# A change to a kernel

A Trainium2 kernel in raw Bass. Each change is traced through the code before it is run; then its result is given, and at the end why.

## The inputs

From the reference program:

~~~python
kernel_name = 'mk_recurrent_d2_jaxref_r8_09fd78'
~~~

The reference program's inputs, by name, type and shape:

~~~text
L0_attn_x: float32 [8, 256, 256]
L0_attn_Wq: float32 [256, 256]
L0_attn_Wk: float32 [256, 64]
L0_attn_Wv: float32 [256, 64]
L0_attn_Wo: float32 [256, 256]
L0_ffn_norm_w: float32 [256]
L0_ffn_gate_w: float32 [16, 256]
L0_ffn_gate_b: float32 [16]
L0_ffn_w1: float32 [16, 512, 256]
L0_ffn_b1: float32 [16, 512]
L0_ffn_w2: float32 [16, 256, 256]
L0_ffn_b2: float32 [16, 256]
L1_attn_wq: float32 [256, 256]
L1_attn_wk: float32 [256, 256]
L1_attn_wv: float32 [256, 256]
L1_attn_wo: float32 [256, 256]
L1_ffn_wq_gate: int32 [704, 256]
L1_ffn_s_gate: float32 [704]
L1_ffn_wq_up: int32 [704, 256]
L1_ffn_s_up: float32 [704]
L1_ffn_wq_down: int32 [256, 704]
L1_ffn_s_down: float32 [256]
~~~

## The kernel

This version passes the check below. Parts that the changes do not touch are left out, as marked.

~~~python
from contextlib import ExitStack
import numpy as np
import concourse.bass as bass
from concourse import mybir
ALU = mybir.AluOpType
ACT = mybir.ActivationFunctionType
AX = mybir.AxisListType
F32 = mybir.dt.float32
F32R = mybir.dt.float32r
BF16 = mybir.dt.bfloat16
I32 = mybir.dt.int32
U32 = mybir.dt.uint32
P = 128
B, T, D = 8, 256, 256
QT = T // P
KC = D // P
NT = B * QT
H0, G0, HD0 = 32, 8, 8
H1, HD1 = 16, 16
E, TOPK, I = 16, 4, 256
BLOCKS = NT * TOPK + E - 1
BPB = 12
HID = 704
HC = (HID + P - 1) // P
ROWS = [min(P, HID - c * P) for c in range(HC)]
# ... lines 26 to 30 left out
def build(nc, a, out):
    tokens = nc.dram_tensor("expert_tokens", [BLOCKS * P, 1], U32).ap()
    t_rows = nc.dram_tensor("normed_rows", [NT * P, D], F32).ap()
    y_rows = nc.dram_tensor("expert_rows", [BLOCKS * P, D], F32).ap()
    s_rows = nc.dram_tensor("attention_rows", [(NT + QT) * P, D], F32).ap()
    with ExitStack() as ctx:
        def sb(name, shape, dt=F32):
            return ctx.enter_context(nc.sbuf_tensor(name, shape, dt))
# ... lines 39 to 46 left out
        m["slots"] = sb("slots", [P, NT + QT, TOPK], U32)
        m["gates"] = sb("gates", [P, NT, TOPK])
        m["block_expert"] = sb("block_expert", [1, BLOCKS], I32)
        m["block_tokens"] = sb("block_tokens", [P, BLOCKS], U32)
        m["token_no"] = sb("token_no", [P, NT], U32)
        m["w_qkv"] = sb("w_qkv", [P, KC, D + 2 * G0 * HD0])
        m["w_o"] = sb("w_o", [P, QT, D])
# ... lines 54 to 56 left out
        m["top"] = sb("top", [P, NT, 8])
        m["chosen"] = sb("chosen", [P, NT, E])
        m["row_of"] = sb("row_of", [P, NT, E])
        m["row_list"] = sb("row_list", [P, NT, 8])
        m["last_block"] = sb("last_block", [P, E])
# ... lines 62 to 67 stand in the diff
        layer1(nc, a, m, y_rows, s_rows, out)
def sems(nc, ctx, names):
    return {n: ctx.enter_context(nc.semaphore(n)) for n in names}
class Chain:
    def __init__(self, eng, sem, base=0):
        self.eng, self.sem, self.base, self.n = eng, sem, base, 0
    def then(self, ins):
        self.n += 1
        ins.then_inc(self.sem, 1)
        return ins
    def wait(self):
        self.eng.wait_ge(self.sem, self.base + self.n)
# ... lines 80 to 85 stand in the diff
    c.link(nc.vector.tensor_scalar(y.bitcast(I32), w.bitcast(I32), -1.0, float(0x5F3759DF), ALU.mult, ALU.add))
    for _ in range(4):
        c.link(nc.vector.tensor_tensor(w, y, y, ALU.mult))
        c.link(nc.vector.scalar_tensor_tensor(out=w, in0=w, scalar=-0.5, in1=v, op0=ALU.mult, op1=ALU.mult))
        c.link(nc.vector.scalar_tensor_tensor(out=y, in0=w, scalar=1.5, in1=y, op0=ALU.add, op1=ALU.mult))
def route(nc, a, m, tokens, t_rows):
    x, mr, bank = m["x"], m["mean_rstd"], m["bank"]
    CH = 4
    with ExitStack() as ctx:
        def sb(name, shape, dt=F32):
            return ctx.enter_context(nc.sbuf_tensor(name, shape, dt))
        x_in = [ctx.enter_context(nc.semaphore(f"x_in{c}")) for c in range(NT // CH)]
        s = sems(nc, ctx, "consts_in cleared vec t_made stored_even stored_odd t_turned t_cols logit_psum "
                          "mask_bf counted attention_in "
                          "pool_set dma_zero".split())
# ... lines 101 to 122 left out
        before = sb("before", [P, P], BF16)
# ... lines 124 to 128 left out
        zeros = sb("zeros", [BLOCKS, P], U32)
        block = ctx.enter_context(nc.Block())
        xv = a["x"].rearrange("b (i p) d -> p (b i) d", p=P)
        @block.sync
        def _(sp):
            for name in ("t_made", "t_cols", "vec", "stored_even", "stored_odd"):
                sp.sem_inc(s[name], 1)
            sp.sem_inc(s["t_turned"], 1 + 1)
# ... lines 137 to 147 left out
            for dst, src in constants:
                sp.dma_start(dst, src).then_inc(s["consts_in"], 16)
            for dst, src in ((m["w_qkv"][:], a["wqkv0"].rearrange("(c p) n -> p c n", p=P)),
                             (m["w_o"][:], a["wo0"].rearrange("(c p) n -> p c n", p=P)),
                             (m["cos"][:], a["cos"]), (m["sin"][:], a["sin"])):
                sp.dma_start(dst, src).then_inc(s["attention_in"], 16)
# ... lines 154 to 166 left out
        def _(pool):
            pool.memset(zeros[:], 0).then_inc(s["pool_set"], 1)
            nc.gpsimd.memset(m["kT"][:].rearrange("p h g t -> p (h g t)").bitcast(F32), 0.0)
            nc.gpsimd.memset(m["v"][:], 0.0).then_inc(s["cleared"], 1)
            pool.wait_ge(s["cleared"], 1)
# ... lines 172 to 178 left out
        def _(pe):
# ... lines 180 to 200 left out
        def _(act):
# ... lines 202 to 209 left out
        def _(dve):
# ... lines 211 to 255 left out
            c.link(dve.tensor_copy(marks[:, :, 0:TOPK], top[:, :, 0:TOPK]))
# ... lines 257 to 263 left out
            for n in range(NT):
                c.link(dve.tensor_tensor(cum[:, n + 1, :], cum[:, n, :], tot[:, n, :], ALU.add))
            c.link(dve.tensor_tensor(cmp[:], cum[:, NT, :].unsqueeze(2).broadcast_to([P, E, NT]),
                                     multiples[:].unsqueeze(1).broadcast_to([P, E, NT]), ALU.is_gt))
            c.link(dve.tensor_reduce(need[:], cmp[:], AX.X, ALU.add))
            c.link(dve.tensor_tensor(cmp[:], need[:].unsqueeze(1).broadcast_to([P, E, E]), upto[:], ALU.mult))
            c.link(dve.tensor_reduce(end[:], cmp[:], AX.X, ALU.add))
            c.link(dve.tensor_tensor(start[:], end[:], need[:], ALU.subtract))
            c.link(dve.tensor_scalar(start[:], start[:], float(P), 1.0, ALU.mult, ALU.add))
            c.link(dve.tensor_tensor(where[:].rearrange("p n e -> p (n e)"), bank[2][:, 0:NT * E],
                                     cum[:, 0:NT, :].rearrange("p n e -> p (n e)"), ALU.add))
            c.link(dve.tensor_tensor(where[:], where[:], start[:].unsqueeze(1).broadcast_to([P, NT, E]), ALU.add))
# ... lines 276 to 279 left out
            dve.tensor_scalar(m["slots"][:, 0:NT, :], best[:, :, 0:TOPK], -1.0, None, ALU.add).then_inc(s["counted"], 2)
CONSTS = 13
def weave(attention, other, steps):
    tick, attending, beside = 0, True, True
    while attending or beside:
        if attending:
            attending = next(attention, "end") != "end"
        for _ in range(steps.get(tick, 0) if attending else 1):
            beside = beside and next(other, "end") != "end"
        tick += 1
def batches(eng, batch):
# ... lines 291 to 294 left out
    batch(B - 1, done, done // 2, BLOCKS - done)
def layer0(nc, a, m, tokens, t_rows, y_rows, s_rows):
# ... lines 297 to 305 left out
    with ExitStack() as ctx:
        def sb(name, shape, dt=F32):
            return ctx.enter_context(nc.sbuf_tensor(name, shape, dt))
        counts = ("xn_made xn_turned xn_cols qkv_psum rot v_made stacked q_turned q_cols k_turned k_cols "
                          "row_scores row_max max_turned max_rows shift_even shift_odd key_scores probs ctx_psum ctx_out "
                          "ctx_turned ctx_norm norm_steps s_psum s_made s_stored "
# ... lines 312 to 322 stand in the diff
        xn = sb("xn", [P, QT, D])
        xnT = sb("xnT", [P, KC, T])
        t1 = sb("rot_a", [P, ROT])
        t2 = sb("rot_b", [P, ROT])
        qT = sb("qT", [P, HJ, T], F32R)
        kT, v = m["kT"], m["v"]
# ... lines 329 to 331 left out
        ended = sb("ended", [1, BLOCKS, E])
        expert_no = sb("expert_no", [1, BLOCKS])
# ... lines 334 to 336 left out
        qs = shared[:, 0:2048].rearrange("p (i n) -> p i n", i=QT)
        ks = shared[:, 2048:2560].rearrange("p (i n) -> p i n", i=QT)
# ... lines 339 to 348 left out
        gate = sb("gate", [P, I])
        lin = sb("lin", [P, I])
        tanh = sb("tanh", [P, I])
        actd = sb("actd", [P, I])
        actT = sb("actT", [P, KC * P])
        y = sb("y", [P, D])
        back = sb("back", [BLOCKS, P], U32)
        back_f = sb("back_f", [BLOCKS, P])
        block = ctx.enter_context(nc.Block())
        @block.sync
        def _(sp):
            for name in counts:
                sp.sem_inc(s[name], 1)
# ... lines 362 to 365 left out
            for k in range(KC):
                sp.dma_start(w1[:, k, :], a["w1"][k * P:(k + 1) * P, :]).then_inc(s["experts_in"], 16)
            sp.wait_ge(s["parts"], 3)
            for k in range(KC):
                sp.dma_start(w2[:, k, :], a["w2"][k * P:(k + 1) * P, :]).then_inc(s["experts_in"], 16)
            def batch(b, first, pairs, blocks):
                def attention():
# ... lines 373 to 378 left out
                    for _ in range(33):
# ... lines 380 to 383 left out
                    for g in range(G0):
                        if 1 <= g < G0 - 1:
                            send_shift(g + 1)
                        for _ in range(4):
                            yield
                    for _ in range(4):
                        yield
                    sp.wait_ge(s["s_made"], 1 + b + 1)
                    sp.dma_start(s_rows.rearrange("(n p) d -> p n d", p=P)[:, bass.ds(b * QT, QT), :],
                                 s_sb[:]).then_inc(s["s_stored"], 16)
                    yield
                def experts():
                    yield
                    for k in range(blocks + 1 if blocks else 0):
# ... lines 398 to 403 left out
                        if k >= 1:
                            sp.wait_ge(s["y_made"], 1 + first + k)
                            sp.dma_start(y_rows[bass.ds((first + k - 1) * P, P), :], y[:]).then_inc(s["y_stored"], 16)
# ... lines 407 to 412 left out
            sp.wait_ge(s["y_stored"], 1 + 16 * BLOCKS)
        @block.gpsimd
        def _(pool):
            def gather(n, u):
                nc.gpsimd.tensor_copy(rows_no[:, u:u + 1], m["block_tokens"][:, bass.ds(n, 1)]).then_inc(s["picked"], 1)
                pool.wait_ge(s["picked"], 1 + 2 * n + 2)
                nc.gpsimd.tensor_tensor(carrier[:, 1:2], carrier[:, 0:1], carrier[:, 0:1], ALU.add).then_inc(s["picked"], 1)
                nc.gpsimd.indirect_dma_start(rows_in[:, u, :], None, t_rows,
                                             bass.IndirectOffsetOnAxis(rows_no[:, u:u + 1], 0)).then_inc(gathered[u], 16)
# ... lines 422 to 424 left out
            for n in range(NT):
                for k in range(TOPK):
                    pool.indirect_dma_start(tokens, bass.IndirectOffsetOnAxis(m["slots"][:, n, k:k + 1], 0),
                                            m["token_no"][:, n:n + 1], None).then_inc(s["scattered"], 16)
            pool.wait_ge(s["scattered"], 16 * NT * TOPK)
            pool.dma_start(back[:], tokens.rearrange("(n p) o -> n (p o)", p=P)).then_inc(s["tokens_back"], 16)
            pool.wait_ge(s["blocks_known"], 1)
            gather(0, 0)
            gather(1, 1)
            def batch(first, pairs, blocks, ahead):
                for k in range(blocks):
                    if k + 2 < blocks + ahead:
                        pool.wait_ge(s["rows_turned"], 1 + (first + k) + 1)
                        pool.wait_ge(gathered[k % 2], 16 * (pairs + k // 2 + 1))
                        gather(first + k + 2, k % 2)
            with pool.Fori(0, B - 2) as b:
                batch(b * BPB, b * (BPB // 2), BPB, 2)
            done = (B - 2) * BPB
# ... lines 443 to 448 stand in the diff
            def batch(b, first, pairs, blocks):
                def attention():
                    yield
                    pe.wait_ge(s["xn_made"], 1 + QT * b + QT)
# ... lines 453 to 461 left out
                    for i in range(QT):
                        for k in range(KC):
                            ins = pe.matmul(C[i][:, 0:QKV], xnT[:, k, i * P:(i + 1) * P], w_qkv[:, k, :],
# ... lines 465 to 469 left out
                    for f in range(4):
                        if f == 0:
                            pe.wait_ge(s["stacked"], 1 + 2 * b + 2)
                        for c in range(2):
                            for i in range(QT):
                                ins = pe.transpose(RING[f][:, (c * QT + i) * P:(c * QT + i + 1) * P],
                                                   qs[:, i, (2 * f + c) * P:(2 * f + c + 1) * P], m["ident"][:])
# ... lines 477 to 479 left out
                    for h in range(2):
                        for i in range(QT):
                            ins = pe.transpose(MISC[:, (h * QT + i) * P:(h * QT + i + 1) * P],
                                               ks[:, i, h * P:(h + 1) * P], m["ident"][:])
# ... lines 484 to 487 left out
                    for f in range(ROW_FILLS):
# ... lines 489 to 492 left out
                        if u == 0:
                            pe.matmul(o[:], qT[:, hj, 0:P], kT[:, hj // 4, :, 0:P], start=True, stop=False)
                            ins = pe.matmul(o[:], m["ident_bf"][:], m["row_mask"][:].unsqueeze(1).broadcast_to([P, 4, P]),
                                            start=False, stop=True)
                        else:
                            pe.matmul(o[:], qT[:, hj, P:T], kT[:, hj // 4, 2 * u - 2:2 * u, :], start=True, stop=False)
# ... lines 499 to 564 left out
                    if blocks == 0:
                        pe.wait_ge(s["tokens_f"], 1)
                        pe.transpose(TB[:, 0:BLOCKS], back_f[:], m["ident"][0:BLOCKS, 0:BLOCKS]).then_inc(s["tokens_turned"], 1)
# ... lines 568 to 619 left out
        def _(act):
            def batch(b, first, pairs, blocks):
                def attention():
# ... lines 623 to 644 left out
                    for g in range(G0):
                        for u in range(3):
# ... lines 647 to 650 left out
                            if u < 2:
                                dst = p0[:, g % 2, 2 * u:2 * u + 2, :].rearrange("p j q -> p (j q)")
                            else:
                                dst = p1[:, g % 2, :, :].rearrange("p j q -> p (j q)")
                            act.activation(dst, S[f % 2][:], ACT.Exp, scale=float(HD0) ** -0.5).then_inc(s["probs"], 1)
# ... lines 656 to 672 left out
                def experts():
# ... lines 674 to 681 left out
                    for k in range(blocks + 1 if blocks else 0):
# ... lines 683 to 697 left out
                        if k >= 1:
                            act.wait_ge(s["y_psum"], 1 + n)
                            act.wait_ge(s["y_stored"], 1 + 16 * (n - 1))
# ... lines 701 to 705 left out
        def _(dve):
            V = nc.vector
            def split_bias():
                dve.wait_ge(s["weights_in"], 16 * 4)
                b12, left, half = w2[:, 0, 0:768], w2[:, 0, 768:1536], w2[:, 0, 1536:1920].bitcast(BF16)
                V.tensor_copy(bias[:], b12).then_inc(s["parts"], 1)
                dve.wait_ge(s["parts"], 1)
# ... lines 713 to 716 left out
                V.tensor_copy(bias[32:64, :], half[32:64, :]).then_inc(s["parts"], 1)
                V.tensor_tensor(bias[64:96, :], left[64:96, :], half[64:96, :], ALU.subtract).then_inc(s["parts"], 1)
# ... lines 719 to 738 left out
            def batch(b, first, pairs, blocks):
# ... lines 740 to 766 left out
                def normalise(n):
# ... lines 768 to 771 left out
                    dst = cx[:, i, h * P:(h + 1) * P].rearrange("p (g j d) -> p j g d", g=4, j=4)
# ... lines 773 to 775 left out
                def attention():
# ... lines 777 to 794 left out
                    for g in range(2, 4):
                        r = slice(32 * g, 32 * g + 32)
                        V.tensor_copy(kT[r, :, g, :], MISC[r, :].rearrange("p (h t) -> p h t", h=2)).then_inc(s["k_cols"], 1)
                    yield
                    for f in range(ROW_FILLS):
# ... lines 800 to 804 left out
                        if u == 0:
                            dst, src = heads[:, 0, h, :, j], o[:].rearrange("p (g t) -> p g t", g=4)
                        else:
                            dst, src = heads[:, 1, h, 2 * u - 2:2 * u, j], o[:].rearrange("p (g t) -> p g t", g=2)
                        V.tensor_reduce(dst, src, AX.X, ALU.max, negate=True).then_inc(s["row_max"], 1)
# ... lines 810 to 831 left out
                    if first_batch:
                        dve.wait_ge(s["tokens_back"], 16)
                        V.tensor_copy(back_f[:], back[:]).then_inc(s["tokens_f"], 1)
                        dve.wait_ge(s["tokens_turned"], 1)
                        V.tensor_copy(m["block_tokens"][:], TB[:, 0:BLOCKS]).then_inc(s["blocks_known"], 1)
                    yield
                def experts():
                    yield
                    for k in range(blocks + 1 if blocks else 0):
                        n = first + k
                        if k < blocks:
                            dve.wait_ge(s["hidden"], 1 + n + 1)
                            dve.wait_ge(s["acted"], 1 + n)
                            V.tensor_scalar(gate[:], HB[:, 0:I], LIMIT, None, ALU.min).then_inc(s["gate_in"], 1)
                            V.tensor_scalar(lin[:], HB[:, I:2 * I], LIMIT, -LIMIT, ALU.min, ALU.max).then_inc(s["lin_in"], 1)
                            dve.wait_ge(s["lin_in"], 1 + n + 1)
                            V.tensor_scalar(lin[:], lin[:], 1.0, 0.5, ALU.add, ALU.mult).then_inc(s["lin_scaled"], 1)
# ... lines 849 to 851 left out
                        if k < blocks:
                            dve.wait_ge(s["tanh_done"], 1 + n + 1)
                            dve.wait_ge(s["act_turned"], 1 + n)
                            V.scalar_tensor_tensor(out=actd[:], in0=tanh[:], scalar=1.0, in1=gate[:],
                                                   op0=ALU.add, op1=ALU.mult).then_inc(s["mid"], 1)
# ... lines 857 to 863 left out
                assert c.n == STEPS, c.n
            batches(dve, batch)
def beside(attention, head, at):
    for tick, _ in enumerate(attention):
        if tick in at:
            next(head, None)
        yield
    assert next(head, None) is None
def layer1(nc, a, m, y_rows, s_rows, out):
# ... lines 873 to 879 left out
    CHOICES = QT * TOPK
    with ExitStack() as ctx:
        def sb(name, shape, dt=F32):
            return ctx.enter_context(nc.sbuf_tensor(name, shape, dt))
        counts = ("s_in picked1 head_steps steps1 f_made f_tanh x_made xn_made1 xn_turned1 xn_cols1 qk_psum v_psum "
                          "v_cols high_parts stacked1 q_turned1 q_cols1 k_turned1 k_low k_high row_scores1 row_max1 max_turned1 "
# ... lines 886 to 908 stand in the diff
        carrier = sb("carrier", [P, 2])
        ready = sb("ready", [P, 2])
# ... lines 911 to 918 stand in the diff
        nmax = sb("nmax1", [P, QT, H1])
        nmaxT = sb("nmaxT1", [H1, 3 * P], F32R)
        p0 = sb("p0_1", [P, 2, 4, T])
        p1 = sb("p1_1", [P, 2, 4, P])
        ctx_sb = sb("ctx_sb1", [P, 2, T])
# ... lines 924 to 930 left out
        down = sb("down", [P, QT, D])
        dtanh = sb("dtanh", [P, QT, D])
        dout = sb("dout", [P, QT, D])
        block = ctx.enter_context(nc.Block())
        @block.sync
# ... lines 936 to 952 stand in the diff
            rd = raw[:].rearrange("p c n -> p (c n)")
            for c in range(HC - 1):
                sp.dma_start(rd[:, c * D:(c + 1) * D], a["w_down"][c * P:(c + 1) * P, :]).then_inc(s["ffn_in"], 16)
            sp.wait_ge(s["cast"], 3)
            sp.dma_start(rd[0:ROWS[-1], 0:D], a["w_down"][(HC - 1) * P:, :]).then_inc(s["ffn_in"], 16)
            def next_rows(b):
                sp.wait_ge(s["x_made"], 1 + QT * b + QT)
                sp.dma_start(s0[:], sv[:, bass.ds(b * QT + QT, QT), :]).then_inc(s["s_in"], 16)
            def batch(b, last):
                def attention():
# ... lines 963 to 968 left out
                    for _ in range(26):
# ... lines 970 to 973 left out
                    for g in range(GROUPS):
                        if 1 <= g < GROUPS - 1:
                            send_shift(g + 1)
                        for _ in range(4):
                            yield
                    for _ in range(4):
# ... lines 980 to 984 left out
                    sp.dma_start(ov[:, bass.ds(b * QT, QT), :], dout[:]).then_inc(s["stored"], 16)
                    yield
                for _ in attention():
# ... lines 988 to 993 left out
            sp.wait_ge(s["s_in"], 1 + 16 * (B + 1))
        @block.gpsimd
        def _(pool):
            pool.memset(ready[:], 0.0).then_inc(s["picked1"], 1)
            pool.wait_ge(s["picked1"], 1 + 1)
# ... lines 999 to 1021 stand in the diff
                pool.wait_ge(s["f_made"], 1 + QT * b)
# ... lines 1023 to 1029 stand in the diff
                    yield
                    yield
                    pe.wait_ge(s["xn_made1"], 1 + QT * b + QT)
                    pe.wait_ge(s["s_made1"], 1 + b)
                    for k in range(KC):
# ... lines 1035 to 1041 left out
                    for i in range(QT):
                        for k in range(KC):
                            ins = pe.matmul(C[i][:], xnT[:, k, i * P:(i + 1) * P], w_qkv[:, k, 0:2 * D],
                                            start=(k == 0), stop=(k == KC - 1))
                        ins.then_inc(s["qk_psum"], 1)
                    for i in range(QT):
                        for k in range(KC):
                            ins = pe.matmul(MISC[:, i * D:(i + 1) * D], xnT[:, k, i * P:(i + 1) * P], w_qkv[:, k, 2 * D:],
# ... lines 1050 to 1055 left out
                    for f_ in range(8):
                        src = qs if f_ < 4 else ks
# ... lines 1058 to 1061 left out
                        for c in range(2):
                            for i in range(QT):
                                j = 2 * (f_ % 4) + c
                                ins = pe.transpose(RING[f_ % 4][:, (c * QT + i) * P:(c * QT + i + 1) * P],
                                                   src[:, i, j * P:(j + 1) * P], m["ident"][:])
# ... lines 1067 to 1070 left out
                    for f_ in range(ROW_FILLS):
# ... lines 1072 to 1074 left out
                        if f_ < GROUPS:
                            for c in range(2):
                                j = 2 * f_ + c
                                pe.matmul(o[:, c * T:(c + 1) * T], qT[:, j, 0:P], kT[:, j, :, 0:P], start=True, stop=False)
                                ins = pe.matmul(o[:, c * T:(c + 1) * T], m["ident_bf"][:],
                                                m["row_mask"][:].unsqueeze(1).broadcast_to([P, 2, P]), start=False, stop=True)
                        else:
                            j = f_ - GROUPS
                            pe.matmul(o[:], qT[:, j, P:T], kT[:, j, :, :], start=True, stop=False)
# ... lines 1084 to 1159 left out
                def feed_forward():
                    for c in range(HC + 2):
                        if c < HC:
                            r = ROWS[c]
                            if c == 0:
                                pe.wait_ge(s["xn_cols1"], 1 + b + 1)
                                pe.wait_ge(s["cast"], 4)
                            pe.wait_ge(s["hid_made"], 1 + HC * b + max(c - 1, 0))
# ... lines 1168 to 1172 left out
                        if c >= 2:
                            d_ = c - 2
                            r = ROWS[d_]
                            pe.wait_ge(s["hid_made"], 1 + HC * b + d_ + 1)
# ... lines 1177 to 1189 left out
        def _(act):
            def head(b):
                yield
                for i in range(QT):
                    act.wait_ge(s["f_made"], 1 + QT * b + i + 1)
                    act.activation(ft[:, i, :], f[:, i, :], ACT.Tanh, scale=0.5).then_inc(s["f_tanh"], 1)
                yield
            def batch(b, last):
                def attention():
# ... lines 1199 to 1210 left out
                    parts = "p (n r c d) -> p n r c d"
# ... lines 1212 to 1223 left out
                    for f_ in range(4):
                        act.wait_ge(s["k_turned1"], 1 + 4 * b + f_ + 1)
                        act.activation(kT[0:64, 2 * f_:2 * f_ + 2, 0, :], RING[f_ % 4][0:64, :].rearrange("p (c t) -> p c t", c=2),
                                       ACT.Copy).then_inc(s["k_low"], 1)
                        yield
                    for _ in range(ROW_FILLS + 1):
# ... lines 1230 to 1234 left out
                    for g in range(GROUPS):
                        for u in range(3):
# ... lines 1237 to 1240 left out
                            dst = (p0[:, g % 2, 2 * u:2 * u + 2, :] if u < 2 else p1[:, g % 2, :, :])
                            act.activation(dst.rearrange("p j q -> p (j q)"), S[f_ % 2][:], ACT.Exp,
                                           scale=float(HD1) ** -0.5).then_inc(s["probs1"], 1)
# ... lines 1244 to 1261 left out
                def feed_forward():
                    for c in range(HC):
                        r = ROWS[c]
                        if c == 0:
                            act.wait_ge(s["scales"], 4)
                        act.wait_ge(s["hid_psum"], 1 + HC * b + c + 1)
                        act.wait_ge(s["hid_mid"], 1 + HC * b + max(c - 1, 0))
# ... lines 1269 to 1273 left out
                weave(attention() if last else beside(attention(), head(b + 1), HEAD_AT), feed_forward(), FFN_AT)
            for _ in head(0):
                pass
            with act.Fori(0, B - 1) as b:
                batch(b, False)
            batch(B - 1, True)
# ... lines 1280 to 1296 stand in the diff
                                           ALU.subtract, ALU.mult))
                for k in range(TOPK):
                    c.wait()
                    for i in range(QT):
                        ins = V.scalar_tensor_tensor(out=f[:, i, :], in0=rows[:, i * TOPK + k, :],
                                                     scalar=m["gates"][:, bass.ds(b * QT + i, 1), k], in1=f[:, i, :],
                                                     op0=ALU.mult, op1=ALU.add)
                        if k < TOPK - 1:
                            c.then(ins)
# ... lines 1306 to 1311 stand in the diff
                                                  op0=ALU.add, op1=ALU.mult))
                c.wait()
                for i in range(QT):
                    c.then(V.scalar_tensor_tensor(out=ft[:, i, :], in0=ft[:, i, :], scalar=0.5, in1=s0[:, i, :],
                                                  op0=ALU.mult, op1=ALU.mult))
                c.wait()
                for i in range(QT):
                    V.tensor_tensor(xs[i], xs[i], ft[:, i, :], ALU.add).then_inc(s["x_made"], 1)
# ... lines 1320 to 1329 left out
                c.link(V.tensor_scalar(ve[:], mv[:, 1, :], EPS, None, ALU.add))
# ... lines 1331 to 1336 left out
                assert c.n == HEAD, c.n
            def batch(b, last):
                c = Chain(dve, s["steps1"], 1 + b * STEPS)
                xs = [x[:, bass.ds(b * QT + i, 1), :].rearrange("p o d -> p (o d)") for i in range(QT)]
                def normalise(g):
                    dve.wait_ge(s["ctx_turned1"], 1 + GROUPS * b + g + 1)
                    o = MISC[:, 0:T].rearrange("p (i j r) -> p i j r", i=QT, j=4)
                    c.link(V.reciprocal(rec[:], o[:, :, :, HD1]))
                    V.tensor_tensor(cx[:, :, 64 * g:64 * g + 64].rearrange("p i (j d) -> p i j d", j=4), o[:, :, :, 0:HD1],
                                    rec[:].unsqueeze(3).broadcast_to([P, QT, 4, HD1]), ALU.mult).then_inc(s["ctx_norm1"], 1)
                def attention():
                    for _ in range(4):
                        yield
                    for i in range(QT):
                        dve.wait_ge(s["qk_psum"], 1 + QT * b + i + 1)
                        q = C[i][:, 0:D].rearrange("p (n o d) -> p n o d", o=1, d=HD1).broadcast_to([P, H1, 2, HD1])
                        k = C[i][:, D:2 * D].rearrange("p (n o d) -> p n o d", o=1, d=HD1).broadcast_to([P, H1, 2, HD1])
                        q4 = qs[:, i, :].rearrange("p (n r c d) -> p n r c d", r=2, c=2, d=HD1)
                        k4 = ks[:, i, :].rearrange("p (n r c d) -> p n r c d", r=2, c=2, d=HD1)
# ... lines 1356 to 1365 left out
                    for _ in range(4):
                        yield
                    for f_ in range(4):
                        dve.wait_ge(s["k_turned1"], 1 + 4 * b + f_ + 1)
                        V.tensor_copy(kT[64:P, 2 * f_:2 * f_ + 2, 1, :],
                                      RING[f_ % 4][64:P, :].rearrange("p (c t) -> p c t", c=2)).then_inc(s["k_high"], 1)
                        yield
                    for f_ in range(ROW_FILLS):
                        dve.wait_ge(s["row_scores1"], 1 + ROW_FILLS * b + f_ + 1)
                        o = RING[f_ % 4]
                        if f_ < GROUPS:
                            dst, src = nmax[:, 0, 4 * f_:4 * f_ + 4], o[:].rearrange("p (g t) -> p g t", g=4)
                        else:
                            j = f_ - GROUPS
                            dst, src = nmax[:, 1, 2 * j:2 * j + 2], o[:].rearrange("p (g t) -> p g t", g=2)
                        V.tensor_reduce(dst, src, AX.X, ALU.max, negate=True).then_inc(s["row_max1"], 1)
# ... lines 1382 to 1388 left out
                    for g in range(GROUPS):
                        for _ in range(3):
# ... lines 1391 to 1400 left out
                    for i in range(QT):
                        if i == 0:
                            dve.wait_ge(s["down_psum"], 1 + HC * b + HC)
                        V.tensor_tensor(down[:, i, :], DOWN[:, i * D:(i + 1) * D], s_down[:], ALU.mult).then_inc(s["down_made"], 1)
                    yield
                    for i in range(QT):
                        dve.wait_ge(s["out_tanh"], 1 + QT * b + i + 1)
                        V.scalar_tensor_tensor(out=dtanh[:, i, :], in0=dtanh[:, i, :], scalar=1.0, in1=down[:, i, :],
                                               op0=ALU.add, op1=ALU.mult).then_inc(s["out_mid"], 1)
# ... lines 1410 to 1416 left out
                    for i in range(QT):
                        V.tensor_tensor(dout[:, i, :], xs[i], dtanh[:, i, :], ALU.add).then_inc(s["out_made"], 1)
                    yield
                def feed_forward():
                    yield
                    for c_ in range(HC):
                        r = ROWS[c_]
                        HB = HIDDEN[c_ % 2]
                        dve.wait_ge(s["hid_tanh"], 1 + HC * b + c_ + 1)
                        dve.wait_ge(s["hid_made"], 1 + HC * b + c_)
                        V.scalar_tensor_tensor(out=hmid[0:r, :], in0=htanh[0:r, c_ % 2, :], scalar=1.0, in1=HB[0:r, 0:T],
                                               op0=ALU.add, op1=ALU.mult).then_inc(s["hid_mid"], 1)
                        dve.wait_ge(s["hid_mid"], 1 + HC * b + c_ + 1)
                        if c_ >= 2:
                            dve.wait_ge(s["down_psum"], 1 + HC * b + c_ - 1)
                        else:
                            dve.wait_ge(s["down_psum"], 1 + HC * b)
                        V.scalar_tensor_tensor(out=hid[0:r, c_ % 2, :], in0=HB[0:r, T:2 * T], scalar=s_both[0:r, c_:c_ + 1],
                                               in1=hmid[0:r, :], op0=ALU.mult, op1=ALU.mult).then_inc(s["hid_made"], 1)
                        yield
# ... lines 1437 to 1443 stand in the diff
            V.scalar_tensor_tensor(out=s_both[:, 0:full], in0=s_gate[:, 0:full], scalar=0.5, in1=s_up[:, 0:full],
                                   op0=ALU.mult, op1=ALU.mult).then_inc(s["scales"], 1)
            V.scalar_tensor_tensor(out=s_both[0:ROWS[-1], full:], in0=s_gate[0:ROWS[-1], full:], scalar=0.5,
                                   in1=s_up[0:ROWS[-1], full:], op0=ALU.mult, op1=ALU.mult).then_inc(s["scales"], 1)
            dve.wait_ge(s["scales"], 2)
            V.tensor_scalar(s_gate[:, 0:full], s_gate[:, 0:full], 0.5, None, ALU.mult).then_inc(s["scales"], 1)
            V.tensor_scalar(s_gate[0:ROWS[-1], full:], s_gate[0:ROWS[-1], full:], 0.5, None, ALU.mult).then_inc(s["scales"], 1)
# ... lines 1451 to 1453 left out
def constants():
# ... lines 1455 to 1467 left out
    return {
# ... lines 1469 to 1474 left out
        "block_no": np.arange(BLOCKS, dtype=np.float32)[None],
# ... lines 1476 to 1480 left out
def layout(inputs):
    g = {k: np.asarray(v) for k, v in inputs.items()}
    wq = g["L0_attn_Wq"].reshape(D, 2, 4, 4, HD0).transpose(0, 1, 3, 2, 4).reshape(D, D)
    full = HID // P * P
    w1 = g["L0_ffn_w1"]
    return {
# ... lines 1487 to 1490 left out
        "w1": w1.reshape(E, I, 2, D).transpose(3, 0, 2, 1).reshape(D, E * 2 * I),
        "w2": g["L0_ffn_w2"].transpose(2, 0, 1).reshape(I, E * D),
        "b12": np.concatenate([g["L0_ffn_b1"].reshape(E, I, 2).transpose(0, 2, 1).reshape(E, 2 * I),
                               g["L0_ffn_b2"]], 1),
        "wqkv1": np.concatenate([g["L1_attn_wq"].T, g["L1_attn_wk"].T, g["L1_attn_wv"].T], 1),
        "wo1": g["L1_attn_wo"].T,
        "w_gate": g["L1_ffn_wq_gate"].T, "w_up": g["L1_ffn_wq_up"].T, "w_down": g["L1_ffn_wq_down"].T,
        **{name + end: part for name in ("s_gate", "s_up") for end, part in (
            ("", g["L1_ffn_" + name][:full].reshape(-1, P).T), ("_rest", g["L1_ffn_" + name][full:, None]))},
# ... lines 1500 to 1514 left out
~~~

## The check

Each version is built for the chip and then run in the instruction-level simulator with its race detector on. The run must end, and the outputs must be finite and agree with the reference within bounds. A version can fail by a data race, a semaphore race, a deadlock, NaN or inf, wrong values, a read of memory that it has not written, or a refusal by the build. The simulator fills memory that was never written with NaN and refuses most reads of bytes that still belong to an earlier tile. The race detector takes semaphore waits and drains, with what follows from them, as order. Queue order serves between TensorE's matmuls and transposes, except in the row-tile case below; on another engine it does not order a compute instruction's write after an earlier compute instruction's read, whatever the distance. It also counts as data races, when nothing orders them, two engines on one PSUM bank and 32-partition quadrant, reads included; two matmuls from different row tiles of one tiling mode into one bank and quadrant; and two Pool instructions in which different Q7 cores both read or both write the same 16 partitions, the cores being counted from each operand's start partition. A wait on an engine's compute instruction covers its earlier compute instructions. Most reads of SBUF or PSUM bytes last written under another tensor's name are refused, padding included.

## Change 1, to the kernel above

~~~diff
--- before.py
+++ after.py
@@ -62,6 +62,7 @@
         m["block_no"] = sb("block_no", [1, BLOCKS])
         m["kT"] = sb("kT", [P, 2, 4, T], F32R)
         m["v"] = sb("v", [P, QT, G0, 32])
+        m["large"] = sb("large", [P, KC * E * 2 * I])
         m["bank"] = [ctx.enter_context(nc.psum_tensor(f"bank{i}", [P, 512], F32)) for i in range(8)]
         route(nc, a, m, tokens, t_rows)
         layer0(nc, a, m, tokens, t_rows, y_rows, s_rows)
@@ -80,6 +81,16 @@
     def link(self, ins):
         self.then(ins)
         self.wait()
+def layer1_data(m):
+    parts, at = {}, 0
+    for name, rows, columns in (("rows", QT * TOPK, D), ("s0", QT, D), ("w_qkv", KC, 3 * D), ("w_o", KC, D),
+                                ("raw", KC, HID), ("w_gate", KC, HID), ("w_up", KC, HID), ("w_down", HC, D),
+                                ("qs", QT, 4 * D), ("ks", QT, 4 * D), ("f", QT, D), ("ft", QT, D)):
+        parts[name] = m["large"][:, at:at + rows * columns].rearrange("p (r c) -> p r c", r=rows)
+        at += rows * columns
+    assert at <= KC * E * 2 * I
+    parts["raw"] = parts["raw"].bitcast(I32)
+    return parts
 RSQRT_STEPS = 14
 def rsqrt(nc, c, v, y, w):
     c.link(nc.vector.tensor_single_scalar(w.bitcast(I32), v.bitcast(I32), 1, ALU.logical_shift_right))
@@ -312,11 +323,11 @@
                           "picked rows_turned rows_cols hidden gate_in lin_in tanh_done lin_scaled mid acted "
                           "act_turned act_cols y_psum y_made y_stored").split()
         s = sems(nc, ctx, ["weights_in", "experts_in", "parts", "set", "bias_steps", "gate_steps", "exp_in", "exp_out", "experts_known", "gathered_even", "gathered_odd",
-                          "scattered", "tokens_back", "tokens_f", "tokens_turned", "blocks_known"] + counts)
+                          "scattered", "layer1_in", "tokens_back", "tokens_f", "tokens_turned", "blocks_known"] + counts)
         gathered = [s["gathered_even"], s["gathered_odd"]]
         w_qkv, w_o, cos, sin = m["w_qkv"], m["w_o"], m["cos"], m["sin"]
         shift_in = [s["shift_even"], s["shift_odd"]]
-        w1 = sb("w1", [P, KC, E * 2 * I])
+        w1 = m["large"][:].rearrange("p (k n) -> p k n", k=KC)
         w2 = sb("w2", [P, KC, E * D])
         pick = sb("pick", [P, E * P], BF16)
         bias = sb("bias", [P, 2 * I + D], BF16)
@@ -443,6 +454,15 @@
             batch(done, done // 2, BLOCKS - done, 0)
             pool.wait_ge(gathered[0], 16 * ((BLOCKS + 1) // 2))
             pool.wait_ge(gathered[1], 16 * (BLOCKS // 2))
+            pool.wait_ge(s["y_stored"], 1 + 16 * BLOCKS)
+            coming = layer1_data(m)
+            for i in range(QT):
+                for k in range(TOPK):
+                    pool.indirect_dma_start(coming["rows"][:, i * TOPK + k, :], None, y_rows,
+                                            bass.IndirectOffsetOnAxis(m["slots"][:, i, k:k + 1], 0)).then_inc(s["layer1_in"], 16)
+            for dst, src in (("w_qkv", "wqkv1"), ("w_o", "wo1"), ("raw", "w_gate")):
+                pool.dma_start(coming[dst], a[src].rearrange("(c p) n -> p c n", p=P)).then_inc(s["layer1_in"], 16)
+            pool.wait_ge(s["layer1_in"], 16 * (QT * TOPK + 3))
         @block.tensor
         def _(pe):
             pe.wait_ge(s["weights_in"], 16 * 4)
@@ -886,23 +906,16 @@
                           "max_rows1 shift_even1 shift_odd1 key_scores1 probs1 ctx_psum1 ctx_out1 ctx_turned1 ctx_norm1 "
                           "cx_turned cx_cols s_psum1 s_made1 "
                           "hid_psum hid_tanh hid_mid hid_made down_psum down_made out_tanh out_mid out_made stored").split()
-        s = sems(nc, ctx, ["attn_in", "ffn_in", "cleared", "cast", "scales", "scales_in", "rows_in1"] + counts)
+        s = sems(nc, ctx, ["counts_set", "ffn_in", "cleared", "cast", "scales", "scales_in", "rows_in1"] + counts)
         shift_in = [s["shift_even1"], s["shift_odd1"]]
-        w_qkv = sb("w_qkv1", [P, KC, 3 * D])
-        w_o = sb("w_o1", [P, KC, D])
-        raw = sb("raw", [P, KC, HID], I32)
-        w_gate = sb("w_gate1", [P, KC, HID])
-        w_up = sb("w_up1", [P, KC, HID])
-        w_down = sb("w_down1", [P, HC, D])
+        data = layer1_data(m)
+        w_qkv, w_o, raw, w_gate, w_up, w_down, s0, rows, f, ft, qs, ks = (
+            data[n] for n in "w_qkv w_o raw w_gate w_up w_down s0 rows f ft qs ks".split())
         s_gate = sb("s_gate", [P, HC])
         s_up = sb("s_up", [P, HC])
         s_both = sb("s_both", [P, HC])
         s_down = sb("s_down", [P, D])
-        s0 = sb("s0", [P, QT, D])
         rows_no = sb("rows_no1", [P, CHOICES], U32)
-        rows = sb("rows1", [P, CHOICES, D])
-        f = sb("f", [P, QT, D])
-        ft = sb("ft", [P, QT, D])
         stats = sb("stats1", [P, QT, 6])
         mv = sb("mv", [P, 2, QT])
         ve = sb("ve1", [P, QT])
@@ -911,8 +924,6 @@
         w2 = sb("w_2", [P, QT])
         xn = sb("xn1", [P, QT, D])
         xnT = sb("xnT1", [P, KC, T])
-        qs = sb("qs1", [P, QT, 4 * D])
-        ks = sb("ks1", [P, QT, 4 * D])
         qT = sb("qT1", [P, PAIRS, T], F32R)
         kT = sb("kT1", [P, PAIRS, 2, T], F32R)
         v = sb("v1", [P, QT, H1, 32])
@@ -936,17 +947,15 @@
         def _(sp):
             for name in counts:
                 sp.sem_inc(s[name], 1)
+            sp.sem_inc(s["counts_set"], 1)
             sv = s_rows.rearrange("(n p) d -> p n d", p=P)
             ov = out.rearrange("b (i p) d -> p (b i) d", p=P)
             sp.dma_start(s0[:], sv[:, 0:QT, :]).then_inc(s["s_in"], 16)
-            sp.dma_start(w_qkv[:], a["wqkv1"].rearrange("(c p) n -> p c n", p=P)).then_inc(s["attn_in"], 16)
-            sp.dma_start(w_o[:], a["wo1"].rearrange("(c p) n -> p c n", p=P)).then_inc(s["attn_in"], 16)
             full = HID // P
             for name, dst in (("s_gate", s_gate), ("s_up", s_up)):
                 sp.dma_start(dst[:, 0:full], a[name]).then_inc(s["scales_in"], 16)
                 sp.dma_start(dst[0:ROWS[-1], full:], a[name + "_rest"]).then_inc(s["scales_in"], 16)
             sp.dma_start(s_down[:], a["s_down"].partition_broadcast(P)).then_inc(s["scales_in"], 16)
-            sp.dma_start(raw[:], a["w_gate"].rearrange("(c p) n -> p c n", p=P)).then_inc(s["ffn_in"], 16)
             sp.wait_ge(s["cast"], 1)
             sp.dma_start(raw[:], a["w_up"].rearrange("(c p) n -> p c n", p=P)).then_inc(s["ffn_in"], 16)
             sp.wait_ge(s["cast"], 2)
@@ -999,23 +1008,25 @@
             def gather_rows(b):
                 nc.gpsimd.tensor_copy(rows_no[:], m["slots"][:, bass.ds(b * QT, QT), :].rearrange("p i k -> p (i k)")
                                       ).then_inc(s["picked1"], 1)
-                pool.wait_ge(s["picked1"], 1 + 2 * b + 2)
+                pool.wait_ge(s["picked1"], 1 + 2 * b)
                 nc.gpsimd.tensor_tensor(ready[:, 1:2], ready[:, 0:1], ready[:, 0:1], ALU.add).then_inc(s["picked1"], 1)
                 for c in range(CHOICES):
                     nc.gpsimd.indirect_dma_start(rows[:, c, :], None, y_rows,
                                                  bass.IndirectOffsetOnAxis(rows_no[:, c:c + 1], 0)).then_inc(s["rows_in1"], 16)
-                pool.wait_ge(s["rows_in1"], 16 * CHOICES * (b + 1))
-            gather_rows(0)
+                pool.wait_ge(s["rows_in1"], 16 * CHOICES * b)
+            pool.memset(kT[:].rearrange("p h g t -> p (h g t)").bitcast(F32), 0.0).then_inc(s["cleared"], 1)
+            pool.memset(v[:], 0.0).then_inc(s["cleared"], 1)
+            pool.wait_ge(s["cleared"], 2)
+            pool.memset(v[:, :, :, HD1:HD1 + 1], 1.0).then_inc(s["cleared"], 1)
             full = HID // P
+            nc.gpsimd.tensor_scalar(w_gate[:], raw[:], -128.0, None, ALU.add).then_inc(s["cast"], 1)
             pool.wait_ge(s["ffn_in"], 16)
-            nc.gpsimd.tensor_scalar(w_gate[:], raw[:], -128.0, None, ALU.add).then_inc(s["cast"], 1)
-            pool.wait_ge(s["ffn_in"], 16 * 2)
             nc.gpsimd.tensor_scalar(w_up[:], raw[:], -128.0, None, ALU.add).then_inc(s["cast"], 1)
             rd = raw[:].rearrange("p c n -> p (c n)")
-            pool.wait_ge(s["ffn_in"], 16 * (2 + full))
+            pool.wait_ge(s["ffn_in"], 16 * (1 + full))
             nc.gpsimd.tensor_scalar(w_down[:, 0:full, :].rearrange("p c n -> p (c n)"), rd[:, 0:full * D], -128.0, None,
                                     ALU.add).then_inc(s["cast"], 1)
-            pool.wait_ge(s["ffn_in"], 16 * (3 + full))
+            pool.wait_ge(s["ffn_in"], 16 * (2 + full))
             nc.gpsimd.tensor_scalar(w_down[0:ROWS[-1], full, :], rd[0:ROWS[-1], 0:D], -128.0, None,
                                     ALU.add).then_inc(s["cast"], 1)
             with pool.Fori(1, B) as b:
@@ -1023,7 +1034,6 @@
                 gather_rows(b)
         @block.tensor
         def _(pe):
-            pe.wait_ge(s["attn_in"], 32)
             pe.wait_ge(s["cleared"], 3)
             def batch(b, last):
                 def attention():
@@ -1280,17 +1290,15 @@
         @block.vector
         def _(dve):
             V = nc.vector
-            V.memset(kT[:].rearrange("p h g t -> p (h g t)").bitcast(F32), 0.0).then_inc(s["cleared"], 1)
-            V.memset(v[:], 0.0).then_inc(s["cleared"], 1)
-            dve.wait_ge(s["cleared"], 2)
-            V.memset(v[:, :, :, HD1:HD1 + 1], 1.0).then_inc(s["cleared"], 1)
             HEAD = QT * (TOPK + 2 + 2) + 3 + RSQRT_STEPS
             STEPS = 2 + GROUPS
-            def head(b):
+            def head(b, first=False):
                 c = Chain(dve, s["head_steps"], 1 + b * HEAD)
                 xs = [x[:, bass.ds(b * QT + i, 1), :].rearrange("p o d -> p (o d)") for i in range(QT)]
-                dve.wait_ge(s["rows_in1"], 16 * CHOICES * (b + 1))
-                dve.wait_ge(s["s_in"], 1 + 16 * (b + 1))
+                if first:
+                    dve.wait_ge(s["counts_set"], 1)
+                else:
+                    dve.wait_ge(s["rows_in1"], 16 * CHOICES * b)
                 for i in range(QT):
                     n = b * QT + i
                     c.then(V.tensor_scalar(f[:, i, :], xs[i], mr[:, 0, bass.ds(n, 1)], mr[:, 1, bass.ds(n, 1)],
@@ -1306,6 +1314,7 @@
                         else:
                             ins.then_inc(s["f_made"], 1)
                 yield
+                dve.wait_ge(s["s_in"], 1 + 16 * (b + 1))
                 for i in range(QT):
                     dve.wait_ge(s["f_tanh"], 1 + QT * b + i + 1)
                     c.then(V.scalar_tensor_tensor(out=ft[:, i, :], in0=ft[:, i, :], scalar=1.0, in1=f[:, i, :],
@@ -1437,7 +1446,7 @@
                     yield
                 weave(attention() if last else beside(attention(), head(b + 1), HEAD_AT), feed_forward(), FFN_AT)
                 assert c.n == STEPS, (c.n, STEPS)
-            for _ in head(0):
+            for _ in head(0, first=True):
                 pass
             full = HID // P
             dve.wait_ge(s["scales_in"], 16 * 5)
~~~

### Trace

1. Hunks in order.
- `m["large"]`: 16384 fp32 per partition, allocated before `route`.
- `layer1_data` carves twelve views from it; `raw` is bitcast to I32.
- layer0: semaphore `layer1_in`; `w1` becomes a view of `large`.
- layer0 Pool tail: wait on `y_stored`, eight gathers into `rows`, three loads (`w_qkv`, `w_o`, `raw`), wait on `layer1_in`.
- layer1: `attn_in` replaced by `counts_set`; twelve tensors become views.
- layer1 SP: `counts_set` increment; three loads removed.
- layer1 Pool: gather counts shifted by one batch; clearing of `kT` and `v` moved here; `ffn_in` thresholds lowered.
- PE: `attn_in` wait removed.
- DVE: clears removed; `head(0, first=True)` waits on `counts_set`; the `s_in` wait moves past the first yield.

2. Do the views fit without overlap? In elements: rows 2048, s0 512 (2560), w_qkv 1536 (4096), w_o 512 (4608), raw 1408 (6016), w_gate 1408 (7424), w_up 1408 (8832), w_down 1536 (10368), qs 2048 (12416), ks 2048 (14464), f 512 (14976), ft 512 (15488). The limit is 2*16*2*256 = 16384, so the assert holds. Each shape equals the removed tensor: `rows` is [P,8,256] with CHOICES = 8, and `w_down` is [P,6,256].

3. Space. In layer0 `w1` was 65536 bytes and `large` is the same, so that sum is unchanged. In layer1 65536 replaces 61952, a growth of 3584 bytes. In `route` all 65536 bytes are new. Layer0 held those bytes beside `w2` (32768 bytes) and more. The route locals are partly left out, so no total can be formed; the printed ones (`zeros` 512 bytes, `before` 256 bytes, routing tables) are small.

4. Can the Pool loads in layer0 overwrite `w1` while PE still reads it? Pool waits for `y_stored` at 1 + 16*79 = 1265. SP adds the initial 1 and 16 per store, and the last store waits `y_made` >= 1 + 79. ACT makes that y after `y_psum`, which PE raises after the second matmul of block 78. The first matmul on `w1` for block 78 precedes it on PE, where matmuls complete in program order. The w1 loads themselves precede the expert matmuls. All reads and writes of the old contents are therefore behind 1265.

5. Are the gathers complete and correctly addressed? The same wait covers every write to `y_rows`. Offsets are `m["slots"][:, i, k:k+1]` for i 0..1 and k 0..3, the same [P,1] U32 form the token scatter uses. Destination `i * TOPK + k` runs 0..7, matching the `rearrange("p i k -> p (i k)")` order of `gather_rows`. Increments total 8*16 + 3*16 = 176, and the wait is 16*(8+3) = 176. Only the full sum passes, so a shared semaphore does not mislead. Pool's new wait needs SP, ACT, PE and DVE only, and their remaining work needs no later Pool instruction; there is no cycle.

6. Dtypes of the loads. `raw` is an I32 view, as the removed tensor was, and `w_gate` was previously loaded into it on SP without a cast. The other two are fp32 views like the old tensors. Bytes are written and read under the name `large`, so the foreign-name rule does not meet them.

7. `head(0)` on DVE loses its `rows_in1` and early `s_in` waits. Who orders `rows`? Pool waits for 176 before its layer0 block ends, and layer1 begins in a new block; the existing gather of `y_rows` by layer1's Pool already needed SP's stores ordered across that boundary. Does the initial +1 on `head_steps` and `f_made` still precede DVE's increments? SP runs `sem_inc(s["counts_set"], 1)` after all counts, and DVE waits on it. ACT then needs `f_made` >= 2, reached only through DVE.

8. The `s_in` wait, moved. The first part of the head reads `xs`, `mr`, `rows`, `gates` and writes `f`; none is `s0`. `s0` is first read in `in1=s0[:, i, :]`, after the new wait of 1+16(b+1): 17, then 33 for b=1, and 129 for b=7. The next load of `s0` waits `x_made` >= 1+2b+2, raised after that read. Does an early write of `f` in head(1) hit ACT's tanh reads of head(0)? DVE waited for both `f_tanh` values in head(0), and its own reads were followed by `c.wait()`. Safe.

9. Gather counts. `picked1`: SP 1, memset 1, giving 2. At b=1 the copy makes 3 and the wait is 1+2 = 3; the add makes 4. At b=2: copy 5, wait 5. At b=7: copy 15, wait 15. `rows_in1`: 128 after b=1, wait 128; 896 after b=7. DVE waits 128*b for b>=1. Before b=1 Pool waits `f_made` >= 3, so both sums of head(0) have read `rows`. This also protects `rows` in later batches, with 15 at b=7.

10. Clears on Pool. Two memsets bring `cleared` to 2, the wait follows, and the ones memset makes 3. The operands are SBUF starting at partition 0, fp32 through the same bitcast that `route` uses. PE waits for 3 before anything. ACT and DVE write `kT` after `k_turned1`, which PE raises; `v` data comes from PE's `v_psum`, so its overwrite follows too. The removed DVE clears carried no other printed wait.

11. Cast chain. The `w_gate` cast reads `raw` with no wait, but Pool itself waited for its load. SP waits `cast` 1 before loading `w_up` into `raw`; `ffn_in` is 16, and Pool waits 16. SP waits `cast` 2, then sends five w_down chunks: 96, Pool waits 16*(1+5) = 96. After `cast` 3 comes the last: 112, Pool waits 112. PE still waits for `cast` 4. Destinations are disjoint views, and `rd[:, 0:1280]` stays inside raw's 1408.

12. PE without `attn_in`: are `w_qkv` and `w_o` ready? Both were in the 176 of step 5, before layer1. `qs`, `ks`, `f` and `ft` lie past element 10368, beyond the three loads and `rows`, so no layer1 write touches data still needed.

13. Weighing. No fault follows from the printed lines. The riskiest new access is the Pool loads over `w1`, closed by `pool.wait_ge(s["y_stored"], 1 + 16 * BLOCKS)`; next is head(0)'s read of `rows`, closed by the 176 wait and the block boundary. The residue is the unseen route space and unseen uses of the views. The forecast is a pass.

Verdict before the run: it passes the check (chance of passing: 81 in 100).

### Result

The version passed the check.

## Why change 1 passed

A near version failed with a semaphore race:

~~~text
SemaphoreRace: Activation (I-5707) waits for semaphore $187 f_made >= 2, which can be met by SP (I-4890) (incremented it to 1), DVE (I-5987) (incremented it to 2) and also by DVE (I-5987) (incremented it to 2), DVE (I-5988) (incremented it to 3): on hardware the wait may pass after either.
~~~

From that version to this one:

~~~diff
--- before.py
+++ after.py
@@ -907,5 +907,5 @@
                           "cx_turned cx_cols s_psum1 s_made1 "
                           "hid_psum hid_tanh hid_mid hid_made down_psum down_made out_tanh out_mid out_made stored").split()
-        s = sems(nc, ctx, ["ffn_in", "cleared", "cast", "scales", "scales_in", "rows_in1"] + counts)
+        s = sems(nc, ctx, ["counts_set", "ffn_in", "cleared", "cast", "scales", "scales_in", "rows_in1"] + counts)
         shift_in = [s["shift_even1"], s["shift_odd1"]]
         data = layer1_data(m)
@@ -948,4 +948,5 @@
             for name in counts:
                 sp.sem_inc(s[name], 1)
+            sp.sem_inc(s["counts_set"], 1)
             sv = s_rows.rearrange("(n p) d -> p n d", p=P)
             ov = out.rearrange("b (i p) d -> p (b i) d", p=P)
@@ -1296,5 +1297,5 @@
                 xs = [x[:, bass.ds(b * QT + i, 1), :].rearrange("p o d -> p (o d)") for i in range(QT)]
                 if first:
-                    assert b == 0
+                    dve.wait_ge(s["counts_set"], 1)
                 else:
                     dve.wait_ge(s["rows_in1"], 16 * CHOICES * b)
~~~

The place that could most easily have broken is the start of `head(0, first=True)`. In layer1, SP raises every name in `counts` by 1, and `f_made` is one of them. Before the change, DVE waited for `s_in` >= 17 before its first `f_made` increment. SP issues that DMA after its `sem_inc` loop, so the wait also ordered SP's increments first. The change moves the `s_in` wait past the first yield, and the rows now come from layer0, so `head(0)` has no `rows_in1` wait either.

The near version had only `assert b == 0` there, which orders nothing at run time. Its message shows the result: ACT's wait for `f_made` >= 2 could be met by SP (I-4890) plus DVE (I-5987), or by DVE (I-5987) and DVE (I-5988). The rule, taken from the message and the check, is that, for increments of 1 that nothing else orders before the wait, an increment that a wait did not count must be ordered after the wait or after the increments that it counted.

Here SP runs `sp.sem_inc(s["counts_set"], 1)` after the loop, and DVE runs `dve.wait_ge(s["counts_set"], 1)` before its first increment. Only SP plus I-5987 can then give 2.

The data are safe too. Pool waits for `y_stored` >= 1265 before overwriting `w1`, and for `layer1_in` >= 176 before its layer0 block ends.

The trace in hindsight. The forecast was right. Step 7 decided it: it noticed that `head(0)` lost its `rows_in1` and early `s_in` waits, asked whether SP's initial +1 still comes first, and closed that with `counts_set`. Step 13 did not rank this place, although the near version broke exactly there; it named the loads over `w1` and the read of `rows` instead.

Recounted and correct: 15488 elements of 16384, 1265, 176, `picked1` 15 at b=7, `rows_in1` 896, `ffn_in` 96 and 112.

Step 3 left the space in `route` open because its tensors are partly left out; the result settles that it builds. The pass also settles, for the simulator, the unseen uses of the views. A run on a chip: not run.

To carry over. When a wait is moved or removed in a kernel where another engine raises the counters by 1 at the start, check which initial increments that wait also ordered. One cure is that some other wait still puts them before each of the engine's own increments that a wait on the counter does not count, unless that increment comes after the wait.
